# A change to a kernel

A Trainium2 kernel in raw Bass. Each change is traced through the code before it is run; then its result is given, and at the end why.

## The inputs

From the reference program:

~~~python
kernel_name = 'mk_perceiver_d1_seqx_r4_1cd5a0'
~~~

The reference program's inputs, by name, type and shape:

~~~text
x: float32 [4, 64, 256]
ctx_512: float32 [4, 1024, 128]
L0_xattn_Wq: float32 [256, 1024]
L0_xattn_Wk: float32 [128, 1024]
L0_xattn_Wv: float32 [128, 1024]
L0_xattn_Wo: float32 [1024, 256]
L0_xattn_bo: float32 [256]
L0_attn_k: float32 [2048, 256]
L0_attn_v: float32 [2048, 256]
L0_ffn_router_w: float32 [8, 256]
L0_ffn_w1: float32 [8, 256, 1024]
L0_ffn_b1: float32 [8, 1024]
L0_ffn_w2: float32 [8, 1024, 256]
L0_ffn_b2: float32 [8, 256]
~~~

## The kernel

This version passes the check below. Parts that the changes do not touch are left out, as marked.

~~~python
from contextlib import ExitStack
from math import log
import itertools
import concourse.bass as bass
from concourse import mybir
F32 = mybir.dt.float32
I32 = mybir.dt.int32
F16 = mybir.dt.float16
ALU = mybir.AluOpType
ACT = mybir.ActivationFunctionType
AX = mybir.AxisListType
P = 128
# ... lines 13 to 15 left out
WSCALE = 256.0
BELOW_ONE = 1.0 - 2.0 ** -24
VSCALE = 256.0
GSCALE = 2.0 ** 14
# ... lines 20 to 24 left out
def perceiver_kernel(nc, x, ctx_in, wq, wk, wv, wo, bo, bank_k, bank_v, router_w, w1, b1, w2, b2, out):
    B, SEQ, D = x.shape
    KEYS, CD = ctx_in.shape[1:]
# ... lines 28 to 31 left out
    E, _, HID = w1.shape
    CAP = int(SEQ * 2.0 / E) + 1
    TOK = B * SEQ
    NJ = TOK // P
    DC = D // P
    KC = KEYS // P
    MC = INNER // P
    NB = NBANK // P
    HC = HID // P
    TPB = H * SEQ // P
    TILES = B * TPB
    GT = 4
    GROUPS = TILES // GT
# ... lines 45 to 50 stand in the diff
        def sem(name):
            return stack.enter_context(nc.semaphore(name))
        x_sb = sb("x_sb", [P, NJ, D])
        xn = sb("xn", [P, NJ, D])
        x1 = sb("x1", [P, NJ, D])
        xT = sb("xT", [P, DC, TOK])
        bo_bc = sb("bo_bc", [P, D])
        region_a = sb("region_a", [P, 4096])
        wk_sb = sb("wk_sb", [P, INNER])
        region_w = sb("region_w", [P, MC * CD])
        ctx_in32 = sb("ctx_in32", [P, 2, KC, CD])
        wv_sb = sb("wv_sb", [P, INNER])
        wo_sb = sb("wo_sb", [P, MC, D])
        region_q = sb("region_q", [P, 4096])
        region_c = sb("region_c", [P, 4096])
        region_x = sb("region_x", [P, 2 * KEYS])
        region_p = sb("region_p", [P, 3 * KEYS])
        region_t = sb("region_t", [P, 8192])
        region_0 = sb("region_0", [P, 4096])
        region_1 = sb("region_1", [P, 4096])
        region_k = sb("region_k", [P, 4096])
        region_v = sb("region_v", [P, NB * D])
# ... lines 73 to 84 stand in the diff
        slot_no = sb("slot_no", [P, NJ, AS])
        count17 = sb("count17", [P, CAP], I32)
# ... lines 87 to 120 left out
        aT = region_w[:, :].rearrange("p (m t) -> p m t", m=MC)
        rb = [r.rearrange("p (m b s) -> p m b s", m=4, b=2)
# ... lines 123 to 137 stand in the diff
        actT = halves(region_t[:, 4096:8192]).rearrange("p w (j i t) -> p w j i t", j=NJ, i=NB)
        v_sb = region_k[:, :]
        v_split = halves(region_v[:, :])
# ... lines 141 to 163 stand in the diff
            return ps[:, r, n * BANK:n * BANK + width]
        def score_ps(g):
            return ps[:, 0, (g % 2) * KEYS:(g % 2 + 1) * KEYS]
        TURN0, TURN1, PV, MISC = range(4)
# ... lines 168 to 174 stand in the diff
        out_done = sem("out_done")
        pool_step = sem("pool_step")
# ... lines 177 to 181 left out
        turned = sem("turned")
# ... lines 183 to 187 left out
        small_ps, small_ok = sem("small_ps"), sem("small_ok")
        ctx_hi = sem("ctx_hi")
        ctx_lo = sem("ctx_lo")
# ... lines 191 to 205 left out
        scored = sem("scored")
# ... lines 207 to 217 left out
        vp_ps = sem("vp_ps")
        early_ps, early_out = sem("early_ps"), sem("early_out")
        vp_out = sem("vp_out")
        bank_ps = sem("bank_ps")
# ... lines 222 to 239 left out
        gather_ps = sem("gather_ps")
        gather_act = sem("gather_act")
# ... lines 242 to 258 stand in the diff
        SETUP = 2
        dma_tiles = {g for g in range(TILES - GT) if g % 3 or g == 0}
        pe_tiles = [g for g in range(TILES) if g not in dma_tiles]
        STEPS = TILES + 2
# ... lines 263 to 279 left out
        def first_unit(g):
            return SETUP + 2 * pe_tiles.index(g)
        EH = E // 2
# ... lines 283 to 291 left out
        def _(sp):
            def load_w1(e):
                n = e % RING
                if n == e:
                    if n == 0:
                        for key in staged_items[-STAGES:]:
                            sp.wait_ge(part_turned[slot(key)], turned_count(key))
# ... lines 299 to 307 stand in the diff
                    sp.wait_ge(w1_lo, DC * (n - 1))
# ... lines 309 to 315 stand in the diff
                load_w1(e)
                load_w2(e)
            sp.dma_start(x_sb[:, :, :], x.rearrange("(j b) s d -> (b s) j d", j=NJ)).then_inc(x_in, 16)
            wq_v = wq.rearrange("(c p) n -> p c n", p=P)
            sp.dma_start(wq_sb[:, :, 0:BANK], wq_v[:, :, 0:BANK]).then_inc(wq_in[0], 16)
            sp.dma_start(wk_sb[:, :], wk).then_inc(wk_in, 16)
# ... lines 322 to 328 stand in the diff
            sp.dma_start(v_sb.rearrange("p (i d) -> p i d", i=NB), bank_v.rearrange("(p i) d -> p i d", i=NB)).then_inc(v_in, 16)
            def context(b):
                sp.wait_ge(ctx_lo, b - 1)
                if b == 2:
                    sp.wait_ge(turned, 2)
                sp.dma_start(ctx_in32[:, b % 2], ctx_v[b]).then_inc(ctx_ld[b], 16)
            context(2)
            def turn_context(b):
                sp.wait_ge(ctx_lo, b + 1)
                if b >= 2:
                    sp.wait_ge(scored, TPB * (b - 1))
# ... lines 340 to 346 left out
            for g in range(TILES):
# ... lines 348 to 358 left out
                if g in k_load_at:
                    n = k_load_at[g]
                    sp.dma_start(k_sb[:, 4 * n:4 * n + 4], k_v[:, 4 * n:4 * n + 4]).then_inc(k_in[n], 16)
                if g == 13:
                    sp.dma_start(wv_sb[:, :], wv).then_inc(wv_in, 16)
                if g == 14:
# ... lines 365 to 380 stand in the diff
                sp.dma_start(out_v[j], fin[:, j]).then_inc(out_done, 16)
            sp.wait_ge(out_done, 16 * NJ)
        @block.gpsimd
        def _(pool):
            steps = 0
            def link(ins):
                nonlocal steps
                steps += 1
                ins.then_inc(pool_step, 1)
                pool.wait_ge(pool_step, steps)
# ... lines 391 to 396 left out
            pool.affine_select(out=ident[:, :], in_=ident[:, :], compare_op=ALU.not_equal, fill=1.0,
                               base=0, pattern=[[-1, P]], channel_multiplier=1).then_inc(consts, 1)
# ... lines 399 to 410 left out
            def rank_constants():
                link(pool.memset(same_batch[:, :], 0.0))
                link(pool.memset(tie_factor[:, :], 1.0))
                for n in range(P // SEQ):
                    rows = slice(n * SEQ, (n + 1) * SEQ)
                    link(pool.memset(same_batch[rows, rows], 1.0))
                    link(pool.tensor_copy(own_column[rows, :], ident[rows, rows]))
                    link(pool.affine_select(out=tie_factor[rows, :], in_=tie_factor[rows, :], compare_op=ALU.is_gt,
                                            fill=BELOW_ONE, base=1, pattern=[[1, SEQ]], channel_multiplier=-1))
                link(pool.iota(count17[:, :], pattern=[[1, CAP]], base=0, channel_multiplier=0))
                link(pool.memset(slot_no[:, :, :], -1.0))
                for j in range(NJ):
# ... lines 423 to 428 stand in the diff
                n = item_no[key]
                if n < POOL_HI:
                    pool.wait_ge(exped, key[1] + 1)
                    link(pool.tensor_copy(staged[:, slot(key), 0], src))
                else:
                    pool.wait_ge(part_hi, n - POOL_HI + 1)
                pool.tensor_tensor(staged[:, slot(key), 1], src, staged[:, slot(key), 0], ALU.subtract).then_inc(part_lo, 1)
            def value_op(n):
                piece, op = divmod(n, 3)
                cols = slice(4 * piece * D, 4 * (piece + 1) * D)
# ... lines 439 to 486 left out
            pool.tensor_tensor(lexp[:, 0, :], euler[:, 0:1].to_broadcast([P, E]), larg[:, :], ALU.pow).then_inc(lexp_pool, 1)
            pool.wait_ge(prob_ok, 1)
            for dst, row, done in ((spread_in[0], own_column, spread_pool), (own_bound[0], tie_factor, bound_pool)):
                for h in range(2):
                    es = slice(h * EH, (h + 1) * EH)
                    pool.tensor_tensor(dst[:, es], per_expert(prob[:, 0, es]), per_token(row[:, :]), ALU.mult).then_inc(done, 1)
            lo, hi = 1, 2
            pool.wait_ge(var_ok, 7)
            power()
            def tokens_lo(j):
# ... lines 497 to 512 stand in the diff
                if u >= 2:
                    pe.wait_ge(turn_dve, u - 1)
            def turn(u, blocks):
                free_unit(u)
                for dst, src, idn in blocks:
                    mm = pe.transpose(dst, src, idn)
                mm.then_inc(turned, 1)
# ... lines 520 to 618 left out
            def values(j, half):
# ... lines 620 to 623 left out
                if j == 0:
                    dst = bank(1, MISC)
# ... lines 626 to 629 left out
                else:
                    dst = bank(1, half)
# ... lines 632 to 649 left out
            def turn_x1(j):
                pe.wait_ge(normed, NJ + j + 1)
                dst = bank(1, MISC)
# ... lines 653 to 704 left out
            def gather(j):
                pe.wait_ge(own_ok, j + 1)
                pe.wait_ge(xn_lo, j + 1)
# ... lines 708 to 714 stand in the diff
                if e < 2:
# ... lines 716 to 723 left out
                if e >= 2:
                    pe.wait_ge(hid_in, 2 * (e - 1))
                for m in range(HC):
                    hid = bank(0, 2 * (e % 2) + m // 4)
                    for c in range(DC):
                        for ww, xw in PARTS:
                            mm = pe.matmul(hid[:, (m % 4) * AS + slots.start:(m % 4) * AS + slots.stop],
                                           w1_split[e % 3][:, ww, c, m * P:(m + 1) * P], xgT[:, xw, c, e, slots],
# ... lines 732 to 778 stand in the diff
                    scores(g)
# ... lines 780 to 790 stand in the diff
                    pe.wait_ge(small_ok, 1)
                    queries(4, bank(1, MISC))
# ... lines 793 to 849 left out
            expert_up(0, slice(0, SLOTS))
            expert_up(1, slice(0, SLOTS))
# ... lines 852 to 867 stand in the diff
            def copy_turned(u, dst):
                act.wait_ge(turned, u + 1)
                act.copy(dst, bank(1, u % 2)).then_inc(turn_act, 1)
            def context_hi(b):
                act.wait_ge(ctx_ld[b], 16)
                act.copy(ctx_sb[:, b, 0], ctx_in32[:, b % 2]).then_inc(ctx_hi, 1)
            def qk_hi_part(n):
                act.wait_ge(qk_ps, n + 1)
                act.mul(qt[:, 0, :, 2 * n:2 * n + 2, :], qk_banks[n].rearrange("p (b q s) -> p b q s", b=B, q=2),
                        HD ** -0.5 / WSCALE).then_inc(qk_hi, 1)
# ... lines 878 to 955 left out
            def load_table(function):
                at_ = next(loads)
# ... lines 958 to 978 left out
            def first_hi(e):
                act.wait_ge(w1_in[e % RING], 16 * (e // RING + 1))
# ... lines 981 to 984 left out
                elif e == 1:
                    act.wait_ge(vp_ps, 2)
                else:
                    act.wait_ge(scored, TILES)
                for c in range(DC):
                    if e < 2:
# ... lines 991 to 1001 stand in the diff
            for n in range(4):
# ... lines 1003 to 1010 stand in the diff
            bank_turned(1, (0,))
# ... lines 1012 to 1021 left out
            load_table(ACT.Gelu)
            gathered(1, [0])
            first_hi(2)
            for e in range(E):
                for half in range(2):
# ... lines 1027 to 1046 stand in the diff
            def link(ins):
                nonlocal steps
                steps += 1
                ins.then_inc(dve_step, 1)
                dve.wait_ge(dve_step, steps)
            def lo_part(dst, hi, src, scale=None):
                if scale:
                    return dve.scalar_tensor_tensor(out=dst, in0=src, scalar=scale, in1=hi, op0=ALU.mult,
                                                    op1=ALU.subtract)
                return dve.tensor_tensor(dst, src, hi, ALU.subtract)
# ... lines 1057 to 1082 left out
            def query_weights_lo(n):
                dve.wait_ge(wq_hi, n + 1)
                cols = slice(256 * n, 256 * (n + 1))
# ... lines 1086 to 1110 left out
            def scale_values(j, half):
                dve.wait_ge(vp_ps if j else early_ps, half + 1)
                dve.wait_ge(misc_act, 4 * j + 3 + half)
                dve.tensor_tensor(aT[:, 4 * half:4 * half + 4, :],
                                  (bank(1, half) if j else bank(1, MISC)).rearrange("p (m t) -> p m t", m=4),
                                  rb[half].rearrange("p m b s -> p m (b s)"), ALU.mult).then_inc(vp_out if j else early_out, 1)
            def x1_lo(j):
                dve.wait_ge(x1T_hi, j + 1)
                lo_part(xT_split[:, 1, :, j * P:(j + 1) * P], xT_split[:, 0, :, j * P:(j + 1) * P],
                        bank(1, MISC, D).rearrange("p (c t) -> p c t", c=DC)).then_inc(x1T_ok, 1)
            def first_lo(e, cs=range(DC)):
                for c in cs:
# ... lines 1123 to 1128 stand in the diff
                    dve.tensor_copy(xgT[:, 1, c, :, j * SLOTS:(j + 1) * SLOTS],
                                    bank(j, 2 * c + 1)[:, 0:E * SLOTS].rearrange("p (e s) -> p e s",
                                                                                 e=E)).then_inc(gather_dve, 1)
            def residual1(j):
                dve.wait_ge(wo_ps, j + 1)
                dve.wait_ge(resid, NJ)
                dve.tensor_tensor(x1[:, j, :], bank(1, MISC)[:, 0:D], x1[:, j, :], ALU.add).then_inc(x1_ok, 1)
# ... lines 1136 to 1168 left out
            def router_spread():
# ... lines 1170 to 1172 left out
                for h in range(2):
                    es = slice(h * EH, (h + 1) * EH)
                    dve.scalar_tensor_tensor(out=spread_in[1][:, es], in0=per_expert(lexp[:, 1, es]), scalar=lrec[:, 1:2],
                                             in1=per_token(own_column[:, :]), op0=ALU.mult, op1=ALU.mult).then_inc(spread_ok, 1)
                for h in range(2):
                    es = slice(h * EH, (h + 1) * EH)
# ... lines 1179 to 1182 left out
            def compare(j, h):
                nonlocal steps
                es = slice(h * EH, (h + 1) * EH)
# ... lines 1186 to 1188 left out
                dve.tensor_tensor(above[j][:, es], bank(j, 2 + h, EH * SEQ).rearrange("p (e t) -> p e t", e=EH),
                                  own_bound[j][:, es], ALU.is_gt).then_inc(dve_step, 1)
                steps += 1
                return steps
            def count(j, h, compared):
                nonlocal steps
                es = slice(h * EH, (h + 1) * EH)
                dve.wait_ge(dve_step, compared)
                dve.tensor_reduce(rank[:, j, es], above[j][:, es], AX.X, ALU.add).then_inc(dve_step, 1)
# ... lines 1198 to 1204 stand in the diff
                if g >= 10 and (g - 10) % GT == 0:
                    copy_attended((g - 10) // GT)
# ... lines 1207 to 1210 left out
                if g < TILES:
                    dve.wait_ge(scored, g + 1)
                    dve.tensor_reduce(nmax[:, g:g + 1], score_ps(g), AX.X, ALU.max, negate=True).then_inc(nmax_ok, 1)
                    dve.wait_ge(nmax_ok, g + 1)
                    dve.tensor_scalar(nbias[:, g:g + 1], nmax[:, g:g + 1], log(PSCALE), None, ALU.add).then_inc(maxed, 1)
# ... lines 1216 to 1222 stand in the diff
                    qk_lo_part(n + 1)
                if g in (1, 3):
                    query_copy((g + 3) // 2)
                if g in recip_at:
# ... lines 1227 to 1231 left out
                    dve.tensor_copy(rden_wide, rden[:, GT * k:GT * k + GT].rearrange("p (q a) -> p q a", a=1).to_broadcast([P, GT, HD])).then_inc(recip, 1)
                if g >= 2 and g - 2 not in dma_tiles:
# ... lines 1234 to 1236 left out
                    for half in range(2):
                        lo_turned(first_unit(q) + half, *(pT[:, q % TURNED, w, 4 * half:4 * half + 4, :] for w in (1, 0)))
                if g == 26:
                    ln2 = variance(x1, [0])
                if g == 27:
                    normalise(x1, [0], ln2)
# ... lines 1243 to 1248 stand in the diff
            scale_values(1, 0)
            scale_values(1, 1)
# ... lines 1251 to 1257 stand in the diff
            x2_turned(0)
            bank_turned(1, [0])
# ... lines 1260 to 1281 left out
            dve.scalar_tensor_tensor(out=prob16[:, :, :, 1], in0=prob[:, :, :], scalar=GSCALE, in1=prob16[:, :, :, 0],
                                     op0=ALU.mult, op1=ALU.subtract).then_inc(prob16_ok, 1)
            gathered(1)
            def add_b1(e):
                for half in range(2):
                    dve.wait_ge(hid_ps, 2 * e + half + 1)
                    if e >= 2:
                        dve.wait_ge(hid_ok, 2 * (e - 2) + half + 1)
                    at_ = e * HC + 4 * half
                    dve.scalar_tensor_tensor(
                        out=h_in[:, e % 2, 4 * half:4 * half + 4, :],
                        in0=bank(0, 2 * (e % 2) + half)[:, 0:4 * AS].rearrange("p (m s) -> p m s", m=4),
                        scalar=1.0 / WSCALE, op0=ALU.mult, op1=ALU.add,
# ... lines 1295 to 1317 stand in the diff
_INS = ['x', 'ctx_512', 'L0_xattn_Wq', 'L0_xattn_Wk', 'L0_xattn_Wv', 'L0_xattn_Wo', 'L0_xattn_bo', 'L0_attn_k',
        'L0_attn_v', 'L0_ffn_router_w', 'L0_ffn_w1', 'L0_ffn_b1', 'L0_ffn_w2', 'L0_ffn_b2']
# ... lines 1320 to 1338 left out
~~~

## The check

Each version is built for the chip and then run in the instruction-level simulator with its race detector on. The run must end, and the outputs must be finite and agree with the reference within bounds. A version can fail by a data race, a semaphore race, a deadlock, NaN or inf, wrong values, a read of memory that it has not written, or a refusal by the build. The simulator fills memory that was never written with NaN and refuses most reads of bytes that still belong to an earlier tile. The race detector takes semaphore waits and drains, with what follows from them, as order. Queue order serves between TensorE's matmuls and transposes, except in the row-tile case below; on another engine it does not order a compute instruction's write after an earlier compute instruction's read, whatever the distance. It also counts as data races, when nothing orders them, two engines on one PSUM bank and 32-partition quadrant, reads included; two matmuls from different row tiles of one tiling mode into one bank and quadrant; and two Pool instructions in which different Q7 cores both read or both write the same 16 partitions, the cores being counted from each operand's start partition. A wait on an engine's compute instruction covers its earlier compute instructions. Most reads of SBUF or PSUM bytes last written under another tensor's name are refused, padding included.

## Change 1, to the kernel above

~~~diff
--- before.py
+++ after.py
@@ -45,6 +45,11 @@
     SLOTS = 2 * CAP
     AS = NJ * SLOTS
     RING = 4
+    GE = 3
+    EGROUPS = [range(n, min(n + GE, E)) for n in range(0, E, GE)]
+    LAST = len(EGROUPS) - 1
+    ROWS = GE * SLOTS
+    SPLIT2 = 3
     with ExitStack() as stack:
         def sb(name, shape, dt=F32):
             return stack.enter_context(nc.sbuf_tensor(name, shape, dt))
@@ -73,12 +78,12 @@
         ident = sb("ident", [P, P])
         ident16 = sb("ident16", [P, P], F16)
         prob16 = sb("prob16", [P, NJ, E, 2], F16)
-        slot_raw = sb("slot_raw", [AS, E])
-        slot_prob = sb("slot_prob", [AS, E])
+        slot_pick = sb("slot_pick", [ROWS, GE, 2])
+        slot_prob = sb("slot_prob", [ROWS, NJ * len(EGROUPS)])
         rw_sb = sb("rw_sb", [E, D])
         rwT = sb("rwT", [P, DC, E])
-        b1_sb = sb("b1_sb", [E * HC, P])
-        b1T = sb("b1T", [P, E * HC])
+        b1_sb = sb("b1_sb", [E * HC + 2 * E, P])
+        b1T = sb("b1T", [P, E * HC + 2 * E])
         same_batch = sb("same_batch", [P, P])
         own_column = sb("own_column", [P, SEQ])
         tie_factor = sb("tie_factor", [P, SEQ])
@@ -123,15 +128,17 @@
               for r in (wk_sb[:, 0:BANK], xT[:, :, :].rearrange("p c t -> p (c t)"))]
         def halves(region, n=None):
             return region.bitcast(F16).rearrange("p (w n) -> p w n", w=2)
-        def result_ps(e):
-            return (bank(0, 0) if e == E - 1 else bank(1, 1))[0:AS, 0:D]
+        def outcome_ps(n, cols=SLOTS):
+            return bank(1, 1)[:, 0:2 * NJ * len(EGROUPS[n]) * cols].rearrange("p (d j e s) -> p d j e s", d=2, j=NJ, s=cols)
+        def rows_ps(n, j):
+            return bank(1, 0)[0:SLOTS * len(EGROUPS[n]), j * D:(j + 1) * D]
         qt = halves(region_q[:, :]).rearrange("p w (b h s) -> p w b h s", b=B, h=H)
         ctx_sb = region_c[:, :].bitcast(F16).rearrange("p (b w c d) -> p b w c d", b=B, w=2, c=KC)
         ctxT = region_x[:, :].bitcast(F16).rearrange("p (n w k) -> p n w k", n=2, w=2)
         w1_split = [halves(r).rearrange("p w (c h) -> p w c h", c=DC)
                     for r in (region_x[:, :], region_a[:, 2048:4096], region_v[:, 0:2048])]
         probs = region_p[:, :].rearrange("p (n k) -> p n k", n=3)
-        b2_bc = region_p[0:AS, 0:E * D].rearrange("p (e d) -> p e d", e=E)
+        b2T = b1T[:, E * HC:].rearrange("p (e d) -> p d e", d=2)
         pT = region_t[:, 0:TURNED * KEYS].bitcast(F16).rearrange("p (n w c q) -> p n w c q", n=TURNED, w=2, c=KC)
         staged = region_0[:, 0:STAGES * KEYS].bitcast(F16).rearrange("p (n w k) -> p n w k", n=STAGES, w=2)
         act_bank = [region_t[:, 2048 * (1 - j):2048 * (2 - j)] for j in range(NJ)]
@@ -141,23 +148,30 @@
         k_sb = region_1[:, :].rearrange("p (i d) -> p i d", i=NB)
         kT = region_1[:, :].bitcast(F16).rearrange("p (i w c n) -> p i w c n", i=4, w=2, c=DC)
         xT_split = halves(wk_sb[:, BANK:BANK + DC * TOK]).rearrange("p w (c t) -> p w c t", c=DC)
-        rings = [region_0, region_k, region_c, region_q]
+        rings = [region_0, region_k, region_q, region_c]
         w1_sb = [r[:, 0:2048].rearrange("p (c n) -> p c n", c=DC) for r in rings]
         w2_sb = [r[:, 2048:4096].rearrange("p (m d) -> p m d", m=HC) for r in rings]
+        w2_split = [halves(r).rearrange("p w (m d) -> p w m d", m=HC)
+                    for r in (ctx_in32[:, :, :, :].rearrange("p b c d -> p (b c d)"), region_p[:, 0:2048], region_a[:, 0:2048])]
         at = 0
         def carve(n):
             nonlocal at
             at += n
             return region_1[:, at - n:at]
-        own = carve(NJ * E * AS // 2).bitcast(F16).rearrange("p (j e s) -> p j e s", j=NJ, e=E)
+        own = carve(NJ * E * SLOTS // 2).bitcast(F16).rearrange("p (j e s) -> p j e s", j=NJ, e=E)
         xgT = halves(carve(DC * E * AS)).rearrange("p w (c e s) -> p w c e s", c=DC, e=E)
-        ownT = carve(TOK).bitcast(F16)[0:AS, :].rearrange("p (n t) -> p n t", n=2)
-        y_split = region_t[0:AS, 0:2 * D].bitcast(F16).rearrange("p (n w d) -> p n w d", n=2, w=2)
-        y_sb = region_t[0:AS, 2304:2304 + 2 * D].rearrange("p (n d) -> p n d", n=2)
-        ownT_last = region_t[0:AS, 2816:2816 + TOK]
+        ownT = carve(TOK).bitcast(F16)[0:ROWS, :].rearrange("p (n t) -> p n t", n=LAST)
+        ownT_last = carve(TOK)[0:SLOTS * len(EGROUPS[LAST]), :]
+        y_last = region_t[0:SLOTS * len(EGROUPS[LAST]), 2304:2304 + NJ * D].rearrange("p (j d) -> p j d", j=NJ)
+        y_split = region_t[0:ROWS, 2816:2816 + LAST * NJ * D].bitcast(F16).rearrange("p (n w j d) -> p n w j d", n=LAST, w=2, j=NJ)
+        y_cols = 2 * NJ * ROWS
+        yT = [region_t[:, 6656 + n * y_cols:6656 + n * y_cols + 2 * NJ * SLOTS * len(es)].rearrange(
+            "p (d j e s) -> p d j e s", d=2, j=NJ, s=SLOTS) for n, es in enumerate(EGROUPS)]
+        slot_all = region_t[0:ROWS, 7936:7936 + NJ * len(EGROUPS) * 2 * GE].rearrange("p (n e w) -> p n e w", e=GE, w=2)
         h_in = region_t[:, 1024:1024 + 2 * HC * AS].rearrange("p (n m s) -> p n m s", n=2, m=HC)
         h_act = region_t[:, 4096:4096 + 2 * HC * AS].rearrange("p (n m s) -> p n m s", n=2, m=HC)
-        fin = region_t[:, 6144:6144 + NJ * D].rearrange("p (j d) -> p j d", j=NJ)
+        h_split = halves(region_t[:, 5184:5184 + 2 * HC * AS]).rearrange("p w (n m s) -> p w n m s", n=2, m=HC)
+        fin = region_t[:, 0:NJ * D].rearrange("p (j d) -> p j d", j=NJ)
         xn_split = halves(region_t[:, 2 * D:2 * D + NJ * D]).rearrange("p w (j d) -> p w j d", j=NJ)
         ps = stack.enter_context(nc.psum_tensor("ps", [P, 2, 4 * BANK], F32))
         def bank(r, n, width=BANK):
@@ -168,7 +182,7 @@
         x_in, wk_in, wv_in, wo_in, bo_in = (sem(f"{n}_in") for n in ("x", "wk", "wv", "wo", "bo"))
         wq_in = [sem(f"wq_half{n}_in") for n in range(2)]
         ctx_ld = [sem(f"ctx{b}_in") for b in range(B)]
-        rw_in, b1_in, b2_in, v_in = (sem(f"{n}_in") for n in ("rw", "b1", "b2", "v"))
+        rw_in, b1_in, v_in = (sem(f"{n}_in") for n in ("rw", "b1", "v"))
         k_in = [sem(f"k_piece{n}_in") for n in range(4)]
         w1_in = [sem(f"w1_slot{n}_in") for n in range(RING)]
         w2_in = [sem(f"w2_slot{n}_in") for n in range(RING)]
@@ -242,17 +256,16 @@
         hid_ps = sem("hid_ps")
         hid_in = sem("hid_in")
         hid_ok = sem("hid_ok")
-        cleared = sem("cleared")
         prob16_ok = sem("prob16_ok")
         slot_ps, slot_read, slot_ok = sem("slot_ps"), sem("slot_read"), sem("slot_ok")
-        b2_scaled = sem("b2_scaled")
         ownT_ps = sem("ownT_ps")
         ownT_ok = sem("ownT_ok")
         y_hi, y_lo = sem("y_hi"), sem("y_lo")
         mixed_last = sem("mixed_last")
-        y_ps = sem("y_ps")
-        y_ok = sem("y_ok")
-        mixed = sem("mixed")
+        y_half, y_ps = sem("y_half"), sem("y_ps")
+        yT_ok, rows_turned = sem("yT_ok"), sem("rows_turned")
+        y_last_dve, y_last_act = sem("y_last_dve"), sem("y_last_act")
+        w2_hi, w2_lo, h_hi, h_lo = sem("w2_hi"), sem("w2_lo"), sem("h_hi"), sem("h_lo")
         fin_ok = sem("fin_ok")
         dve_step = sem("dve_step")
         act_step = sem("act_step")
@@ -299,9 +312,9 @@
                     if n == 1:
                         sp.wait_ge(v_lo, 4)
                     if n == 2:
+                        sp.wait_ge(scored, TILES)
+                    if n == 3:
                         sp.wait_ge(pv_ps, TILES)
-                    if n == 3:
-                        sp.wait_ge(scored, TILES)
                 elif n < 2:
                     sp.wait_ge(first_split, DC * (n + 1))
                 else:
@@ -309,7 +322,9 @@
                 sp.dma_start(w1_sb[n], w1[e].rearrange("(c p) n -> p c n", p=P)).then_inc(w1_in[n], 16)
             def load_w2(e):
                 n = e % RING
-                if e >= RING:
+                if RING <= e < RING + SPLIT2:
+                    sp.wait_ge(w2_lo, 2 * (e - RING + 1))
+                elif e >= RING:
                     sp.wait_ge(y_ps, e - RING + 1)
                 sp.dma_start(w2_sb[n], w2[e].rearrange("(m p) d -> p m d", p=P)).then_inc(w2_in[n], 16)
             def expert(e):
@@ -322,7 +337,8 @@
             ctx_v = ctx_in.rearrange("b (p c) d -> b p c d", c=KC)
             sp.dma_start(ctx_in32[:, 0], ctx_v[0]).then_inc(ctx_ld[0], 16)
             sp.dma_start(rw_sb[:, :], router_w).then_inc(rw_in, 16)
-            sp.dma_start(b1_sb[:, :], b1.rearrange("e (m p) -> (e m) p", p=P)).then_inc(b1_in, 16)
+            sp.dma_start(b1_sb[0:E * HC, :], b1.rearrange("e (m p) -> (e m) p", p=P)).then_inc(b1_in, 16)
+            sp.dma_start(b1_sb[E * HC:E * HC + 2 * E, :], b2.rearrange("e (m p) -> (e m) p", p=P)).then_inc(b1_in, 16)
             sp.dma_start(wq_sb[:, :, BANK:INNER], wq_v[:, :, BANK:INNER]).then_inc(wq_in[1], 16)
             sp.dma_start(bo_bc[:, :], bo.rearrange("(a d) -> a d", a=1).to_broadcast([P, D])).then_inc(bo_in, 16)
             sp.dma_start(ctx_in32[:, 1], ctx_v[1]).then_inc(ctx_ld[1], 16)
@@ -365,16 +381,16 @@
                     sp.dma_start(wo_sb[:, :, :], wo.rearrange("(m p) d -> p m d", p=P)).then_inc(wo_in, 16)
             expert(0)
             expert(1)
-            sp.wait_ge(turned, first_unit(TILES - 1) + 2)
-            sp.dma_start(b2_bc, b2.rearrange("(a e) d -> a e d", a=1).to_broadcast([AS, E, D])).then_inc(b2_in, 16)
+            expert(2)
             expert(3)
-            expert(2)
-            for e in range(RING, RING + 3):
-                load_w1(e)
-            load_w2(RING)
-            load_w1(RING + 3)
-            for e in range(RING + 1, E):
-                load_w2(e)
+            load_w1(4)
+            load_w2(4)
+            load_w1(5)
+            load_w2(5)
+            load_w2(6)
+            load_w1(6)
+            load_w1(7)
+            load_w2(7)
             out_v = out.rearrange("(j b) s d -> j (b s) d", j=NJ)
             for j in range(NJ):
                 sp.wait_ge(fin_ok, j + 1)
@@ -423,6 +439,12 @@
                     for n in range(2):
                         at_ = j * SLOTS + n * CAP
                         link(pool.tensor_copy(slot_no[64 * n:64 * n + 64, j, at_:at_ + CAP], count17[64 * n:64 * n + 64, :]))
+                link(pool.memset(slot_pick[:, :, :], 1.0 / GSCALE))
+                for w in range(2):
+                    link(pool.affine_select(out=slot_pick[:, :, w], in_=slot_pick[:, :, w], compare_op=ALU.is_gt, fill=0.0,
+                                            base=1, pattern=[[-SLOTS, GE]], channel_multiplier=1))
+                    link(pool.affine_select(out=slot_pick[:, :, w], in_=slot_pick[:, :, w], compare_op=ALU.is_gt, fill=0.0,
+                                            base=SLOTS, pattern=[[SLOTS, GE]], channel_multiplier=-1))
                 link(pool.tensor_copy(ident16[:, :], ident[:, :]))
                 pool.sem_inc(consts, 1)
             def staged_lo(key, src):
@@ -497,16 +519,15 @@
                 pool.wait_ge(xn_hi, j + 1)
                 pool.tensor_tensor(xn_split[:, 1, j, :], xn[:, j, :], xn_split[:, 0, j, :], ALU.subtract).then_inc(xn_lo, 1)
             tokens_lo(0)
-            pool.wait_ge(bank_ps, 4 * NJ)
-            for other in range(NJ):
-                pool.memset(own[:, 1 - other, :, other * SLOTS:(other + 1) * SLOTS], 0.0).then_inc(cleared, 1)
             tokens_lo(1)
-            for e in range(E - 1):
-                pool.wait_ge(y_hi, e + 1)
-                if e >= 2:
-                    pool.wait_ge(mixed, e - 1)
-                pool.tensor_tensor(y_split[:, e % 2, 1, :], y_sb[:, e % 2, :], y_split[:, e % 2, 0, :],
-                                   ALU.subtract).then_inc(y_lo, 1)
+            for e in range(SPLIT2):
+                for half in range(2):
+                    ms = slice(4 * half, 4 * half + 4)
+                    pool.wait_ge(hid_ok, 2 * e + half + 1)
+                    if e >= 2:
+                        pool.wait_ge(y_ps, e - 1)
+                    pool.tensor_tensor(h_split[:, 1, e % 2, ms, :], h_act[:, e % 2, ms, :], h_split[:, 0, e % 2, ms, :],
+                                       ALU.subtract).then_inc(h_lo, 1)
         @block.tensor
         def _(pe):
             def free_unit(u):
@@ -708,7 +729,7 @@
                 for c in range(DC):
                     for w in range(2):
                         mm = pe.matmul(bank(j, 2 * c + w)[:, 0:E * SLOTS], xn_split[:, w, j, c * P:(c + 1) * P],
-                                       own[:, j, :, j * SLOTS:(j + 1) * SLOTS],
+                                       own[:, j, :, :].rearrange("p e s -> p (e s)"),
                                        start=True, stop=True)
                         mm.then_inc(gather_ps, 1)
             def expert_up(e, slots):
@@ -732,47 +753,68 @@
                                            start=(c == 0 and ww + xw == 0), stop=(c == DC - 1 and ww == 1))
                     if m % 4 == 3 and slots.stop == AS:
                         mm.then_inc(hid_ps, 1)
+            def owned(n, j):
+                return own[:, j, EGROUPS[n].start:EGROUPS[n].stop, :].rearrange("p e s -> p (e s)")
             def slot_probs():
-                pe.wait_ge(cleared, NJ)
                 pe.wait_ge(prob16_ok, 1)
-                for e in range(E):
+                for n, es in enumerate(EGROUPS):
                     for j in range(NJ):
-                        at_ = 2 * (NJ * e + j)
-                        mm = pe.matmul(bank(0, 3)[0:AS, 480 + at_:480 + at_ + 2], own[:, j, e, :], prob16[:, j, e, :], start=True, stop=True)
+                        at_ = 480 + 2 * (NJ * es.start + j * len(es))
+                        mm = pe.matmul(bank(0, 3)[0:SLOTS * len(es), at_:at_ + 2 * len(es)], owned(n, j),
+                                       prob16[:, j, es.start:es.stop, :].rearrange("p e w -> p (e w)"), start=True, stop=True)
                 mm.then_inc(slot_ps, 1)
-            def turn_own(e):
-                if e:
-                    pe.wait_ge(ownT_ok, e)
+            def turn_own(n):
                 for j in range(NJ):
-                    mm = pe.matmul(bank(1, 0)[0:AS, j * P:(j + 1) * P], own[:, j, e, :], ident16[:, :], start=True, stop=True)
+                    dst = bank(1, 2) if n == LAST else bank(1, 0)[:, n * TOK:(n + 1) * TOK]
+                    mm = pe.matmul(dst[0:SLOTS * len(EGROUPS[n]), j * P:(j + 1) * P], owned(n, j), ident16[:, :],
+                                   start=True, stop=True)
                 mm.then_inc(ownT_ps, 1)
             def expert_down(e):
-                pe.wait_ge(w2_in[e % RING], 16 * (e // RING + 1))
-                pe.wait_ge(hid_ok, 2 * (e + 1))
-                if e == E - 1:
-                    pe.wait_ge(hid_in, 2 * (E - 1))
-                elif e:
-                    pe.wait_ge(y_ok, e)
-                for m in range(HC):
-                    mm = pe.matmul(result_ps(e), h_act[:, e % 2, m, :], w2_sb[e % RING][:, m, :],
-                                   start=(m == 0), stop=(m == HC - 1))
+                n, q = divmod(e, GE)
+                if e < SPLIT2:
+                    pe.wait_ge(w2_lo, 2 * (e + 1))
+                    pe.wait_ge(h_hi, 2 * (e + 1))
+                    parts = [(w2_split[e][:, ww], h_split[:, hw, e % 2]) for ww, hw in ((0, 0), (1, 0), (0, 1))]
+                else:
+                    pe.wait_ge(w2_in[e % RING], 16 * (e // RING + 1))
+                    pe.wait_ge(hid_ok, 2 * (e + 1))
+                    parts = [(w2_sb[e % RING], h_act[:, e % 2])]
+                if n and q == 0:
+                    pe.wait_ge(yT_ok, 2 * n)
+                for d in range(2):
+                    for k, (weight, hidden) in enumerate(parts):
+                        if k == 2:
+                            pe.wait_ge(h_lo, 2 * (e + 1))
+                        for m in range(HC):
+                            mm = pe.matmul(outcome_ps(n)[:, d, :, q, :], weight[:, m, d * P:(d + 1) * P],
+                                           hidden[:, m, :].rearrange("p (j s) -> p j s", j=NJ),
+                                           start=(m == 0 and k == 0), stop=(m == HC - 1 and k == len(parts) - 1))
+                    if e == E - 1 and d == 0:
+                        mm.then_inc(y_half, 1)
                 mm.then_inc(y_ps, 1)
-            def mix(e):
-                pe.wait_ge(ownT_ok, e + 1)
+            def turn_rows(n):
+                if n == 0:
+                    pe.wait_ge(ownT_ok, 1)
+                else:
+                    pe.wait_ge(y_lo, NJ * n)
+                for d in range(2):
+                    pe.wait_ge(yT_ok, 2 * n + d + 1)
+                    for j in range(NJ):
+                        mm = pe.transpose(rows_ps(n, j)[:, d * P:(d + 1) * P], yT[n][:, d, j].rearrange("p e s -> p (e s)"),
+                                          ident[:, :])
+                        if d:
+                            mm.then_inc(rows_turned, 1)
+            def mix(n):
+                pe.wait_ge(ownT_ok, 2)
                 for w in range(2):
-                    if w == 0:
-                        pe.wait_ge(y_hi, e + 1)
-                    else:
-                        pe.wait_ge(y_lo, e + 1)
                     for j in range(NJ):
-                        mm = pe.matmul(bank(1, 2 + j)[:, 0:D], ownT[:, e % 2, j * P:(j + 1) * P], y_split[:, e % 2, w, :],
-                                       start=(e == 0 and w == 0), stop=False)
-                mm.then_inc(mixed, 1)
+                        pe.wait_ge(y_lo if w else y_hi, NJ * n + j + 1)
+                        pe.matmul(bank(1, 2 + j)[:, 0:D], ownT[:, n, j * P:(j + 1) * P], y_split[:, n, w, j, :],
+                                  start=(n == 0 and w == 0), stop=False)
             def mix_last():
-                pe.wait_ge(ownT_ok, E)
-                pe.wait_ge(y_ok, E)
                 for j in range(NJ):
-                    pe.matmul(bank(1, 2 + j)[:, 0:D], ownT_last[:, j * P:(j + 1) * P], y_sb[:, (E - 1) % 2, :],
+                    pe.wait_ge(y_last_act if j else y_last_dve, 1)
+                    pe.matmul(bank(1, 2 + j)[:, 0:D], ownT_last[:, j * P:(j + 1) * P], y_last[:, j, :],
                               start=False, stop=True).then_inc(mixed_last, 1)
             for g in range(STEPS):
                 if g < TILES:
@@ -780,11 +822,11 @@
                 if g == 0:
                     pe.wait_ge(wkT_dve, 1)
                     pe.wait_ge(rw_ok, 1)
-                    pe.wait_ge(b1_in, 16)
+                    pe.wait_ge(b1_in, 32)
                     for c in range(DC):
                         pe.transpose(bank(1, MISC)[:, c * E:(c + 1) * E], rw_sb[:, c * P:(c + 1) * P], ident[0:E, 0:E])
-                    pe.transpose(bank(1, MISC)[:, 64:64 + E * HC], b1_sb[:, :],
-                                 ident[0:E * HC, 0:E * HC]).then_inc(small_ps, 1)
+                    pe.transpose(bank(1, MISC)[:, 64:64 + E * HC + 2 * E], b1_sb[:, :],
+                                 ident[0:E * HC + 2 * E, 0:E * HC + 2 * E]).then_inc(small_ps, 1)
                 if g == 1:
                     pe.wait_ge(q_act, 2)
                     query_keys(2, (bank(1, TURN0), bank(1, TURN1)))
@@ -852,16 +894,18 @@
             gather(1)
             slot_probs()
             expert_up(0, slice(SLOTS, AS))
-            turn_own(0)
-            pe.wait_ge(slot_read, 1)
+            for n in range(LAST + 1):
+                turn_own(n)
+            pe.wait_ge(slot_read, 2)
             for e in range(E):
                 if e + 1 < E:
                     expert_up(e + 1, slice(SLOTS if e == 0 else 0, AS))
-                if e + 1 < E:
-                    turn_own(e + 1)
+                if e and e % GE == 0:
+                    turn_rows(e // GE - 1)
                 expert_down(e)
-                if e:
-                    mix(e - 1)
+                if e and e % GE == 0:
+                    mix(e // GE - 1)
+            turn_rows(LAST)
             mix_last()
         @block.scalar
         def _(act):
@@ -991,11 +1035,23 @@
                         act.wait_ge(first_scaled, DC * e + c + 1)
                     act.mul(w1_split[e % 3][:, 0, c], w1_sb[e % RING][:, c], 1.0 if e < 2 else WSCALE).then_inc(w1_hi, 1)
             first_hi(0)
-            def result_hi(e):
-                act.wait_ge(y_ok, e + 1)
-                if e >= 2:
-                    act.wait_ge(mixed, e - 1)
-                act.copy(y_split[:, e % 2, 0, :], y_sb[:, e % 2, :]).then_inc(y_hi, 1)
+            def rows_hi(n):
+                act.wait_ge(slot_ok, 3)
+                for j in range(NJ):
+                    act.wait_ge(rows_turned, NJ * n + j + 1)
+                    act.mul(y_split[:, n, 0, j, :], rows_ps(n, j), slot_prob[:, NJ * n + j:NJ * n + j + 1]).then_inc(y_hi, 1)
+            def second_hi(e, pieces=range(2)):
+                act.wait_ge(w2_in[e], 16)
+                if e == 0:
+                    act.wait_ge(ctx_lo, B)
+                elif e == 1:
+                    act.wait_ge(turned, first_unit(TILES - 1) + 2)
+                else:
+                    act.wait_ge(vp_ps, 2)
+                for n in pieces:
+                    ms = slice(4 * n, 4 * n + 4)
+                    act.mul(w2_split[e][:, 0, ms, :], w2_sb[e][:, ms, :], WSCALE).then_inc(w2_hi, 1)
+            second_hi(0)
             bank_norm(0, range(4))
             load_table(ACT.Gelu)
             recip_copy(GROUPS - 1)
@@ -1003,8 +1059,11 @@
                 bank_gelu(0, n)
             bank_turned(0, (0, 1))
             bank_turned(0, (2, 3))
+            second_hi(1)
             first_hi(1)
+            second_hi(2, [0])
             x1_turned(1)
+            second_hi(2, [1])
             bank_norm(1, range(4))
             bank_gelu(1, 0)
             bank_gelu(1, 1)
@@ -1027,20 +1086,23 @@
                     act.wait_ge(hid_in, 2 * e + half + 1)
                     if e >= 2:
                         act.wait_ge(y_ps, e - 1)
+                    if e < SPLIT2:
+                        act.activation(h_split[:, 0, e % 2, 4 * half:4 * half + 4, :], h_in[:, e % 2, 4 * half:4 * half + 4, :],
+                                       ACT.Gelu).then_inc(h_hi, 1)
                     act.activation(h_act[:, e % 2, 4 * half:4 * half + 4, :], h_in[:, e % 2, 4 * half:4 * half + 4, :],
                                    ACT.Gelu).then_inc(hid_ok, 1)
                 if e == 0:
-                    act.wait_ge(b2_in, 16)
-                    act.wait_ge(slot_ok, 1)
-                act.mul(b2_bc[:, e, :], b2_bc[:, e, :], slot_prob[:, e:e + 1]).then_inc(b2_scaled, 1)
-                act.wait_ge(ownT_ps, e + 1)
-                if 2 <= e < E - 1:
-                    act.wait_ge(mixed, e - 1)
-                act.copy(ownT_last if e == E - 1 else ownT[:, e % 2, :], bank(1, 0)[0:AS, 0:TOK]).then_inc(ownT_ok, 1)
-                if e:
-                    result_hi(e - 1)
+                    act.wait_ge(ownT_ps, LAST)
+                    act.copy(ownT.rearrange("p n t -> p (n t)"), bank(1, 0)[0:ROWS, 0:LAST * TOK]).then_inc(ownT_ok, 1)
+                    act.wait_ge(ownT_ps, LAST + 1)
+                    act.copy(ownT_last, bank(1, 2)[0:SLOTS * len(EGROUPS[LAST]), 0:TOK]).then_inc(ownT_ok, 1)
+                if e and e % GE == 0:
+                    rows_hi(e // GE - 1)
                 if e + 3 < E:
                     first_hi(e + 3)
+            act.wait_ge(rows_turned, NJ * (LAST + 1))
+            act.mul(y_last[:, 1, :], rows_ps(LAST, 1),
+                    slot_prob[0:SLOTS * len(EGROUPS[LAST]), NJ * LAST + 1:NJ * LAST + 2]).then_inc(y_last_act, 1)
         @block.vector
         def _(dve):
             steps = 0
@@ -1123,6 +1185,11 @@
                     dve.wait_ge(w1_hi, DC * e + c + 1)
                     lo_part(w1_split[e % 3][:, 1, c], w1_split[e % 3][:, 0, c], w1_sb[e % RING][:, c],
                             WSCALE).then_inc(w1_lo, 1)
+            def second_lo(e, pieces=range(2)):
+                for n in pieces:
+                    dve.wait_ge(w2_hi, 2 * e + n + 1)
+                    ms = slice(4 * n, 4 * n + 4)
+                    lo_part(w2_split[e][:, 1, ms, :], w2_split[e][:, 0, ms, :], w2_sb[e][:, ms, :], WSCALE).then_inc(w2_lo, 1)
             def gathered(j):
                 for c in range(DC):
                     dve.wait_ge(gather_ps, 2 * (DC * j + c) + 2)
@@ -1198,7 +1265,7 @@
                 steps += 1
             def positions(j):
                 dve.wait_ge(dve_step, steps)
-                dve.tensor_tensor(own[:, j, :, j * SLOTS:(j + 1) * SLOTS], slot_no[:, j:j + 1, j * SLOTS:(j + 1) * SLOTS].to_broadcast([P, E, SLOTS]),
+                dve.tensor_tensor(own[:, j, :, :], slot_no[:, j:j + 1, j * SLOTS:(j + 1) * SLOTS].to_broadcast([P, E, SLOTS]),
                                   rank[:, j, :].rearrange("p (e a) -> p e a", a=1).to_broadcast([P, E, SLOTS]),
                                   ALU.is_equal).then_inc(own_ok, 1)
             for g in range(STEPS):
@@ -1216,7 +1283,11 @@
                 if g == 0:
                     dve.wait_ge(small_ps, 1)
                     dve.tensor_copy(rwT[:, :, :], bank(1, MISC, DC * E))
-                    dve.tensor_copy(b1T[:, :], bank(1, MISC)[:, 64:64 + E * HC]).then_inc(small_ok, 1)
+                    dve.tensor_copy(b1T[:, :], bank(1, MISC)[:, 64:64 + E * HC + 2 * E]).then_inc(dve_step, 1)
+                    steps += 1
+                    dve.wait_ge(dve_step, steps)
+                    scaled = b1T[:, E * HC:E * HC + 2 * SPLIT2]
+                    dve.tensor_scalar(scaled, scaled, WSCALE, None, ALU.mult).then_inc(small_ok, 1)
                 if g in (1, 3, 4):
                     n = 2 * ((g + 1) // 2) if g != 4 else 6
                     qk_lo_part(n)
@@ -1243,6 +1314,7 @@
                 if g == 29:
                     x1_lo(0)
             copy_attended(GROUPS - 2) if (STEPS - 1 - 10) // GT < GROUPS - 2 else None
+            second_lo(0)
             mean_square(0)
             copy_attended(GROUPS - 1)
             bank_turned(0, (0,))
@@ -1251,7 +1323,10 @@
             bank_turned(0, (1, 2, 3))
             residual1(1)
             normalise(x1, [1], variance(x1, [1]))
+            second_lo(1, [0])
             x1_lo(1)
+            second_lo(1, [1])
+            second_lo(2)
             mean_square(1)
             residual2(0)
             ln = variance(x2, [0])
@@ -1295,23 +1370,51 @@
                         in1=b1T[:, at_:at_ + 4].rearrange("p (m a) -> p m a", a=1).to_broadcast([P, 4, AS]),
                     ).then_inc(hid_in, 1)
             dve.wait_ge(slot_ps, 1)
-            dve.tensor_reduce(slot_raw[:, :], bank(0, 3)[0:AS, 480:480 + 4 * E].rearrange("p (e n) -> p e n", e=E), AX.X,
-                              ALU.add).then_inc(slot_read, 1)
-            dve.wait_ge(slot_read, 1)
-            dve.tensor_scalar(slot_prob[:, :], slot_raw[:, :], 1.0 / GSCALE, None, ALU.mult).then_inc(slot_ok, 1)
-            dve.wait_ge(slot_ok, 1)
+            def picked(rows, n):
+                return slot_pick[0:rows, 0:n, :].rearrange("p e w -> p (e w)").rearrange("p (a n) -> p a n", a=1)
+            slots = bank(0, 3)[:, 480:480 + 2 * NJ * E]
+            whole = NJ * LAST
+            last_rows, last_n = SLOTS * len(EGROUPS[LAST]), len(EGROUPS[LAST])
+            all_slots = slot_all[:, 0:whole].rearrange("p n e w -> p n (e w)")
+            last_slots = slot_all[0:last_rows, whole:whole + NJ, 0:last_n, :].rearrange("p n e w -> p n (e w)")
+            dve.tensor_tensor(all_slots, slots[0:ROWS, 0:whole * 2 * GE].rearrange("p (n k) -> p n k", n=whole),
+                              picked(ROWS, GE).to_broadcast([ROWS, whole, 2 * GE]), ALU.mult).then_inc(slot_read, 1)
+            dve.tensor_tensor(last_slots, slots[0:last_rows, whole * 2 * GE:].rearrange("p (n k) -> p n k", n=NJ),
+                              picked(last_rows, last_n).to_broadcast([last_rows, NJ, 2 * last_n]), ALU.mult).then_inc(slot_read, 1)
+            dve.wait_ge(slot_read, 2)
+            dve.tensor_reduce(slot_prob[:, 0:whole], all_slots, AX.X, ALU.add).then_inc(slot_ok, 1)
+            dve.tensor_reduce(slot_prob[0:last_rows, whole:whole + NJ], last_slots, AX.X, ALU.add).then_inc(slot_ok, 1)
+            dve.wait_ge(slot_ok, 2)
+            dve.tensor_scalar(slot_prob[:, 0:NJ], slot_prob[:, 0:NJ], 1.0 / WSCALE, None, ALU.mult).then_inc(slot_ok, 1)
+            dve.wait_ge(slot_ok, 3)
+            def collect(n, d):
+                es = EGROUPS[n]
+                bias = b2T[:, d, es.start:es.stop].rearrange("p (a e b) -> p a e b", a=1, b=1).to_broadcast([P, NJ, len(es), SLOTS])
+                dve.tensor_tensor(yT[n][:, d], outcome_ps(n)[:, d], bias, ALU.add).then_inc(yT_ok, 1)
+            def rows_lo(n):
+                for j in range(NJ):
+                    dve.wait_ge(y_hi, NJ * n + j + 1)
+                    dve.scalar_tensor_tensor(out=y_split[:, n, 1, j, :], in0=rows_ps(n, j), scalar=slot_prob[:, NJ * n + j:NJ * n + j + 1],
+                                             in1=y_split[:, n, 0, j, :], op0=ALU.mult, op1=ALU.subtract).then_inc(y_lo, 1)
             add_b1(0)
             for e in range(E):
                 if e + 1 < E:
                     add_b1(e + 1)
+                if e and e % GE == 0:
+                    rows_lo(e // GE - 1)
                 if e + 2 < E:
                     first_lo(e + 2)
-                dve.wait_ge(y_ps, e + 1)
-                dve.wait_ge(b2_scaled, e + 1)
-                if e >= 2:
-                    dve.wait_ge(y_lo, e - 1)
-                dve.scalar_tensor_tensor(out=y_sb[:, e % 2, :], in0=result_ps(e), scalar=slot_prob[:, e:e + 1],
-                                         in1=b2_bc[:, e, :], op0=ALU.mult, op1=ALU.add).then_inc(y_ok, 1)
+                if e % GE == GE - 1:
+                    dve.wait_ge(y_ps, e + 1)
+                    for d in range(2):
+                        collect(e // GE, d)
+            dve.wait_ge(y_half, 1)
+            collect(LAST, 0)
+            dve.wait_ge(y_ps, E)
+            collect(LAST, 1)
+            dve.wait_ge(rows_turned, NJ * LAST + 1)
+            dve.tensor_scalar(y_last[:, 0, :], rows_ps(LAST, 0), slot_prob[0:last_rows, NJ * LAST:NJ * LAST + 1], None,
+                              ALU.mult).then_inc(y_last_dve, 1)
             for j in range(NJ):
                 dve.wait_ge(mixed_last, j + 1)
                 dve.tensor_tensor(fin[:, j, :], bank(1, 2 + j)[:, 0:D], x2[:, j, :], ALU.add).then_inc(fin_ok, 1)
~~~

### Trace

1. Hunks in order.
 - Constants: GE=3, EGROUPS, LAST, ROWS, SPLIT2. Tiles: slot_raw becomes slot_pick, slot_prob is reshaped, b1_sb and b1T grow by 2E.
 - Views: outcome_ps in bank(1,1), rows_ps in bank(1,0), b2T, rings reordered, w2_split in ctx_in32, region_p and region_a; own, ownT, ownT_last, y_last, y_split, yT, slot_all, h_split and fin are placed.
 - Semaphores: b2_in, cleared, b2_scaled, y_ok and mixed go; y_half, yT_ok, rows_turned, y_last_*, w2_hi, w2_lo, h_hi and h_lo come.
 - SP: waits for ring slots 2 and 3, load_w2 and the load order; b2 now arrives in b1_sb.
 - Pool: slot_pick constants; memsets of own and the old y_lo loop removed; h_lo loop added.
 - PE: gather, slot_probs, turn_own, expert_down, turn_rows, mix, mix_last, main loop.
 - ACT: rows_hi, second_hi, h_hi activation, ownT copies, y_last. DVE: second_lo, b2 scaling, slot reduction, collect, rows_lo, final lines.

2. Numbers. count17 has CAP=17 columns, and the views fit E=8, SEQ=64, P=128, NJ=2, DC=2, D=256, HC=8. So SLOTS=34, AS=68, ROWS=102, EGROUPS=[0..2],[3..5],[6,7], LAST=2. TILES=32. `ps` is [P, 2, 4*BANK]; eight banks of 2 KiB give BANK=512 fp32.

3. region_t. h_in 1024:2112, y_last 2304:2816, y_split 2816:3840, h_act 4096:5184, h_split 5184:6272, yT 6656:7064, 7064:7472 and 7472:7744, slot_all 7936:7972, fin 0:512, xn_split 512:1024. None overlaps another. The older actT and act_bank contents are consumed by PE work that precedes expert_up, and the new writers wait on semaphores that follow from it.

4. region_1. The carves are 272 + 1088 + 256 + 256 = 1872 of 4096 columns. `own` loses its memset, but `positions` now writes all SLOTS of each expert, and gather, slot_probs and turn_own read only that. Dropping `cleared` leaves no unwritten bytes. The removed `bank_ps` wait protected only those memsets among the printed lines.

5. b2. Two DMAs raise b1_in and PE waits for 32, their full sum. The transpose takes 80 rows into columns 64:144 of MISC. DVE copies, waits on dve_step, then multiplies the six entries of experts 0..2 by 256. Group 0 of slot_prob is divided by 256, and those experts use w2 scaled by WSCALE. The scaling matches.

6. w2 split. Could second_hi(0) overwrite a live context? `act.wait_ge(ctx_lo, B)` closes it. second_hi(1) writes region_p after the last PE turn, and w2_in[1] was issued after SP's part_turned waits. second_hi(2) waits vp_ps 2, as first_hi(1) does for the other half of region_a; what else lives in region_a's first half is in left-out lines. load_w2(4), (5) and (6) wait for w2_lo 2, 4 and 6, and each lo waits for its hi, so both readers of the slot are finished.

7. Rings. Slot 2 is now region_q, which held qt, and waits for scored; slot 3 is region_c, which held ctx_sb, and waits for pv_ps. The two waits were exchanged together with the buffers.

8. h_split. For e=2 ACT waits y_ps 1; PE raised it after waiting h_lo 2, so Pool has finished reading h_act[0]. Pool waits for hid_ok, and ACT's earlier h_hi write is covered by that. For e=3 and e=4, y_ps 2 and 3 imply h_lo 4 and 6. The reuse is ordered.

9. Slot probabilities. Columns are 0 and 6 for group 0, 12 and 18 for group 1, 24 and 28 for group 2. DVE reads [0:24] as 4×6 and [24:32] as 2×4. slot_pick keeps 34e ≤ p < 34(e+1). PE waits slot_read 2 before writing bank(0,3) again, so DVE and PE are apart there.

10. Deadlock. PE at e=3 does expert_up(4), turn_rows(0), expert_down(3), mix(0). turn_rows(0) needs yT_ok 1 and 2, collected by DVE at e=2 after y_ps 3, which PE raised at e=2. mix(0) needs y_hi and y_lo, produced by ACT and DVE at e=3 after add_b1(4), which needs only expert_up(4). SP's last load needs y_ps 4, which needs w2 of expert 3, already loaded. No cycle appears.

11. bank(1,0). `rows_ps(n, j)` is `bank(1, 0)[..., j * D:(j + 1) * D]`: j=0 takes columns 0:256 and j=1 columns 256:512, one bank, partitions from 0 in both. Is every reader kept off while PE writes the other half? With d=1, PE transposes j=0 and raises rows_turned to 1, then transposes j=1 into the same bank. ACT in rows_hi(0) waits slot_ok 3 and `rows_turned, NJ * n + j + 1` = 1 for j=0, then runs `act.mul(y_split[:, n, 0, j, :], rows_ps(n, j), ...)`. The j=1 transpose is later in PE's queue than the increment that ACT waited for. PE has no wait between the two transposes, and ACT waits for 2 only before its own j=1. Nothing orders PE's write and ACT's read. The Trainium skill's PSUM page says TensorE writing and ScalarE reading one bank and quadrant collide even at disjoint columns. The check counts this as a data race.

12. The pair ACT and DVE in the same bank. ACT's j=0 read raises y_hi to 1. rows_lo(0) waits y_hi 1 and reads rows_ps(0,0), while ACT goes on to read rows_ps(0,1) after rows_turned 2. DVE's read and ACT's second read are unordered, on the same quadrants of one bank; the rule includes reads. The same holds for n=1.

13. bank(1,1). For e=7, `mm.then_inc(y_half, 1)` follows the d=0 matmuls, and PE goes straight to d=1 in `outcome_ps(2)[:, 1, ...]`, same bank. DVE's `collect(LAST, 0)` waits only y_half 1. PE's writes and DVE's read are again unordered.

14. The final rows. `y_last_dve` is made after rows_turned 5 while PE may still do j=1 of group 2, and ACT reads j=1 after 6 without waiting for DVE. These are further conflicts of the same kind in bank(1,0).

15. Other places. turn_own(2) writes bank(1,2), and mix(0) starts there only after ownT_ok 2, so ACT's read is complete. turn_rows(0) waits ownT_ok 1 and turn_rows(1) and (2) wait y_lo, so the earlier readers of bank(1,0) are finished at the start of each turn. Matmul dtypes pair fp16 with fp16 and fp32 with fp32. The `bias` broadcast in collect has three free dimensions, which looks legal.

16. Weighing. The scaling, layouts and buffer reuse hold, and no build refusal is visible. The conflicts of steps 11 to 14 rest on printed lines and are unordered on every schedule. The first met is at turn_rows(0): PE's j=1 transposes against ACT's j=0 read of bank(1,0). The forecast is a data race by PSUM bank conflict.

Verdict before the run: it fails with a data race (chance of passing: 5 in 100).

### Result

The version failed with a data race.

~~~text
PsumBankConflict: PSUM bank conflict (core 0): Activation READ(ps) and the earlier PE WRITE(ps) both use PSUM bank 4, partitions 0-31, and nothing orders them: the earlier instruction is PE instruction #1939 and engine Activation is only synchronized with PE instructions through #1938.
Prior Instruction I-2617 :  PE Matmult out=[dt.float32@ps_set+2432:[[4096, 102], [1, 128]]] in=[dt.float32@ident_set:[[128, 128], [1, 128]], dt.float32@region_t_set+6962:[[8192, 128], [1, 102]]] start_tensor_calc=True stop_tensor_calc=True is_transpose=True tile_size=(128, 128) tile_position=(0, 0)  update:S[rows_turned]++1
Current Instruction I-3335 : ACT Activation wait:S[rows_turned]>=1 out=[dt.float16@region_t_set+5632:[[16384, 102], [1, 256]]] in=[dt.float32@ps_set+2048:[[4096, 102], [1, 256]], 0, dt.float32@slot_prob_set:[[6, 102], [1, 1]], 0] func=ActivationFunctionType.Identity  update:S[y_hi]++1
~~~

## Trying a fix

Step 11 found it: in bank 4, the PE transpose #1939 writes while `rows_hi` reads after `rows_turned` 1, which covers PE only through #1938. Every reader must follow the pair's writes and the other engine's reads; steps 12 to 14 name the same slip and are mended too.

~~~diff
--- before.py
+++ after.py
@@ -263,5 +263,5 @@
         y_hi, y_lo = sem("y_hi"), sem("y_lo")
         mixed_last = sem("mixed_last")
-        y_half, y_ps = sem("y_half"), sem("y_ps")
+        y_ps = sem("y_ps")
         yT_ok, rows_turned = sem("yT_ok"), sem("rows_turned")
         y_last_dve, y_last_act = sem("y_last_dve"), sem("y_last_act")
@@ -790,6 +790,4 @@
                                            hidden[:, m, :].rearrange("p (j s) -> p j s", j=NJ),
                                            start=(m == 0 and k == 0), stop=(m == HC - 1 and k == len(parts) - 1))
-                    if e == E - 1 and d == 0:
-                        mm.then_inc(y_half, 1)
                 mm.then_inc(y_ps, 1)
             def turn_rows(n):
@@ -1039,5 +1037,5 @@
                 act.wait_ge(slot_ok, 3)
                 for j in range(NJ):
-                    act.wait_ge(rows_turned, NJ * n + j + 1)
+                    act.wait_ge(rows_turned, NJ * (n + 1))
                     act.mul(y_split[:, n, 0, j, :], rows_ps(n, j), slot_prob[:, NJ * n + j:NJ * n + j + 1]).then_inc(y_hi, 1)
             def second_hi(e, pieces=range(2)):
@@ -1102,4 +1100,5 @@
                     first_hi(e + 3)
             act.wait_ge(rows_turned, NJ * (LAST + 1))
+            act.wait_ge(y_last_dve, 1)
             act.mul(y_last[:, 1, :], rows_ps(LAST, 1),
                     slot_prob[0:SLOTS * len(EGROUPS[LAST]), NJ * LAST + 1:NJ * LAST + 2]).then_inc(y_last_act, 1)
@@ -1394,5 +1393,5 @@
             def rows_lo(n):
                 for j in range(NJ):
-                    dve.wait_ge(y_hi, NJ * n + j + 1)
+                    dve.wait_ge(y_hi, NJ * (n + 1))
                     dve.scalar_tensor_tensor(out=y_split[:, n, 1, j, :], in0=rows_ps(n, j), scalar=slot_prob[:, NJ * n + j:NJ * n + j + 1],
                                              in1=y_split[:, n, 0, j, :], op0=ALU.mult, op1=ALU.subtract).then_inc(y_lo, 1)
@@ -1409,9 +1408,8 @@
                     for d in range(2):
                         collect(e // GE, d)
-            dve.wait_ge(y_half, 1)
+            dve.wait_ge(y_ps, E)
             collect(LAST, 0)
-            dve.wait_ge(y_ps, E)
             collect(LAST, 1)
-            dve.wait_ge(rows_turned, NJ * LAST + 1)
+            dve.wait_ge(rows_turned, NJ * (LAST + 1))
             dve.tensor_scalar(y_last[:, 0, :], rows_ps(LAST, 0), slot_prob[0:last_rows, NJ * LAST:NJ * LAST + 1], None,
                               ALU.mult).then_inc(y_last_dve, 1)
~~~

PE finishes both transposes before ACT reads, DVE reads only after both ACT reads, and the next turn waits for `y_lo`. For the last group DVE reads first and ACT follows `y_last_dve`; `collect(LAST, 0)` waits for all of expert 7. PE needs none of the postponed signals to reach these counts, so no cycle arises. The remaining risk is a second fault hidden behind the first, perhaps in buffer reuse that rests on left-out lines. Chance of passing: 82 in 100.

The patched version passed the check.

The pass confirms that the reported fault and its relatives are cured in the simulator; it was not run on a chip. Giving up the `y_half` overlap is needed in one bank. No hunk was tested alone. The forecast's "needs none of the postponed signals to reach these counts" is false: `pe.wait_ge(yT_ok, 2 * n + d + 1)` awaits the delayed `collect(LAST, 0)`, and later turns await `y_lo`. Neither closes a cycle. "Every reader must follow the pair's writes and the other engine's reads" is too strict: two engines need only an order, in either direction, and in the last group DVE reads before ACT.

## Why change 1 failed

The deciding rule comes from the message and the check's text: two engines on one PSUM bank and quadrant need an order, reads included. The Trainium skill's PSUM page agrees, even for disjoint columns.

Before the change, one signal released each whole result: DVE waited for `y_ps`, and PE waited for `y_ok` before the next result in `bank(1, 1)`; the last one went to `bank(0, 0)`. In `bank(1, 0)`, `ownT_ps` and `ownT_ok` did the same.

By that page the hardware does not arbitrate: an overlap in time raises `PSUM_COLLISION` and mostly gives the reader wrong data. A run on a chip can therefore give wrong values; how often these two overlap in time was not measured.

The trace in hindsight. Step 11 decided it. One step overstates. Step 10 says that `add_b1(4)` "needs only expert_up(4)", but its printed line `dve.wait_ge(hid_ok, 2 * (e - 2) + half + 1)` also waits for ACT's Gelu of expert 2; that adds no cycle. Step 4 says that the `bank_ps` wait "protected only those memsets"; it also stood before `tokens_lo(1)` on the Pool queue, but that has its own wait for `xn_hi`. The patched version still omits the wait, and the check found nothing.

Steps 12 to 14 named relatives that the message does not report. The patched version orders them with waits and keeps the banks as the change set them. Its pass in the simulator also settles, for the check, the deadlock, scaling and buffer-reuse doubts of steps 5 to 10. Step 6's doubt about the first half of `region_a` rested on left-out lines.

To carry over. When a change packs two results into one PSUM bank and signals each separately, check that the read released by the first signal is ordered, in either direction, against the writer's remaining instructions in that bank and quadrant and against any other engine's accesses there, whatever the columns.
